# A change to a kernel

A Trainium2 kernel in raw Bass. Each change is traced through the code before it is run; then its result is given, and at the end why.

## The inputs

From the reference program:

~~~python
kernel_name = 'mk_conv_preact_d1_conv_nchw256_r4_00f009'
_drawn_inputs = setup_inputs
def setup_inputs(seed: int=0):
    np.random.seed(seed)
    _w = jnp.asarray
    def _rec_inputs():
        import jax
        import jax.numpy as jnp
        _gk = jax.random.key(seed)
        x = -0.0002091 + 1 * jax.random.normal(jax.random.fold_in(_gk, 1), (32, 64, 56, 56), jnp.float32)
        return x
    x = _rec_inputs()
    def _L0_conv_setup():
        import jax, jax.numpy as jnp
        import numpy as np
        BOUND = 1.0
        key = jax.random.key(seed)
        kx, kw = jax.random.split(key)
        x = jax.random.normal(kx, (32, 64, 56, 56), dtype=jnp.float32)
        fan_in = 64 * 3 * 3
        fan_out = 64 * 3 * 3
        std = 2.0 * np.sqrt(2.0 / (fan_in + fan_out))
        W = jax.random.normal(kw, (64, 64, 3, 3), dtype=jnp.float32) * std
        return {'x': x, 'W': W}
    _L0_conv_all = _L0_conv_setup()
    _L0_conv_in = {k: v for k, v in _L0_conv_all.items() if k in ('W',)}
    del _L0_conv_all
    return {'x': x, 'L0_conv_W': _L0_conv_in['W']}
def setup_inputs(seed=0):
    import zlib
    import numpy as np
    out = dict(_drawn_inputs(seed))
    spreads = {}
    factors = {}
    for name, (base, spread) in spreads.items():
        noise = np.random.default_rng([zlib.crc32(name.encode()), seed]).standard_normal(out[name].shape)
        drawn = base * np.exp(spread * noise) if base else spread * noise
        out[name] = jnp.asarray(drawn.astype(out[name].dtype))
    for name, factor in factors.items():
        out[name] = (out[name] * factor).astype(out[name].dtype)
    return out
~~~

## The kernel

This version passes the check below. Lines that stand in the diff are not repeated here, as marked.

~~~python
from contextlib import ExitStack
import concourse.bass as bass
from concourse import mybir
F32 = mybir.dt.float32
F16 = mybir.dt.float16
ALU = mybir.AluOpType
ACT = mybir.ActivationFunctionType
# ... lines 8 to 18 stand in the diff
    assert 2 * C == 128 and CO == C and C // GROUPS == 2 and KH == KW == 3
# ... lines 20 to 52 stand in the diff
        def sb(name, shape, dt):
            return ctx.enter_context(nc.sbuf_tensor(name, shape, dt))
# ... lines 55 to 81 stand in the diff
        ident_step = sem("ident_step")
# ... lines 83 to 443 stand in the diff
            pe.wait_ge(w_step, 2)
            for t in range(TAPS):
                for lanes in (LOW, HIGH):
                    mm = pe.matmul(psum[lanes, t // 8, (t % 8) * CO:(t % 8 + 1) * CO],
                                   w_sign[:, t, :], ident[:], start=True, stop=True)
# ... lines 449 to 487 stand in the diff
    import concourse.bacc as _bacc
    from concourse import mybir as _mybir
    from concourse.bass_utils import run_bass_kernel_spmd as _run
    nc = _bacc.Bacc("TRN2", target_bir_lowering=False, num_devices=1)
    arrays, args = {}, []
    for name in _INS:
        a = _np.ascontiguousarray(inputs[name])
        arrays[f"in_{name}_dram"] = a
        args.append(nc.dram_tensor(f"in_{name}_dram", a.shape, _mybir.dt.from_np(a.dtype), kind="ExternalInput").ap())
    shape = tuple(inputs["x"].shape)
    args.append(nc.dram_tensor("out_0_dram", shape, _mybir.dt.float32, kind="ExternalOutput").ap())
    conv_preact_kernel(nc, *args)
    r = _run(nc, [arrays], core_ids=[0])
    return r.results[0]["out_0_dram"]
~~~

## The check

Each version is built for the chip and then run in the instruction-level simulator with its race detector on. The run must end, and the outputs must be finite and agree with the reference within bounds. A version can fail by a data race, a semaphore race, a deadlock, NaN or inf, wrong values, a read of memory that it has not written, or a refusal by the build. The simulator fills memory that was never written with NaN and refuses most reads of bytes that still belong to an earlier tile.

## Change 1, to the kernel above

~~~diff
--- before.py
+++ after.py
@@ -8,11 +8,11 @@
 GROUPS = 32
 EPS = 1e-5
 SCALE = 2.0 ** 9
-XRING = 4
-ORING = 4
-TRING = 2
+XRING = 8
+HRING = 3
 NRING = 2
-WARM_UP = 25
+AHEAD = 5
+WARM_UP = 24
 def conv_preact_kernel(nc: bass.Bass, x: bass.AP, w: bass.AP, out: bass.AP):
     B, C, H, W = x.shape
     CO, _, KH, KW = w.shape
@@ -20,33 +20,21 @@
     assert (C // GROUPS) * H * W * SCALE ** 2 < 65504.0 ** 2
     PAIRS = B // 2
     HW = H * W
-    BR = 8
+    TAPS = KH * KW
+    BR = 7
     BN = BR * W
     NB = H // BR
-    TAPS = KH * KW
-    GR = [range(0, 2), range(2, 4), range(4, 6), range(6, 7)]
-    NG = len(GR)
-    PARTS = [range(0, 2), range(2, NG)]
-    NP = len(PARTS)
+    assert NB == 8 and BN <= 512
+    CUTS = [0, 15, 29, 43, 56]
+    CHUNKS = list(zip(CUTS[:-1], CUTS[1:]))
+    NC = len(CHUNKS)
+    SN = 8 * W
+    NS = HW // SN
+    PARTS = [range(0, 4), range(4, NS)]
     PARTS0 = [range(0, 2), range(2, 4), range(4, 5), range(5, 6), range(6, 7)]
-    def elements(blocks):
-        return slice(blocks[0] * BN, (blocks[-1] + 1) * BN)
-    def part_of(groups):
-        return slice(GR[groups[0]][0] * BN, (GR[groups[-1]][-1] + 1) * BN)
-    assert BN <= 512 and H % BR == 0 and GR[-1][-1] == PARTS0[-1][-1] == NB - 1
-    assert PAIRS % XRING == 0 and PAIRS > XRING and XRING % TRING == 0 and TRING == NRING
-    assert ORING == XRING
-    FIRST = [(0, 9), (9, 17), (17, 25), (25, 41), (41, 56)]
-    REST = [(0, 14), (14, 28), (28, 42), (42, 56)]
-    NF, NR = len(FIRST), len(REST)
-    POOL_B = [3, 2]
-    EARLY = [NF - 1, 2]
-    def chunks(first):
-        return FIRST if first else REST
-    def chunks_done(pair, c, first):
-        return c + 1 if first else (pair - 1) * NR + NF + c + 1
-    def chunk_of_row(row, first):
-        return next(c for c, (a, b) in enumerate(chunks(first)) if a <= row < b)
+    assert PAIRS % XRING == 0 and (PAIRS - 1) % HRING == 0
+    HI_OF_FIRST = 3
+    LO_OF_FIRST = 2
     x_pairs = x.rearrange("(n b) c h w -> n (b c) (h w)", b=2)
     out_pairs = out.rearrange("(n b) c h w -> n (b c) (h w)", b=2)
     with ExitStack() as ctx:
@@ -55,27 +43,26 @@
         def sem(name):
             return ctx.enter_context(nc.semaphore(name))
         xbuf = sb("xbuf", [128, XRING, HW], F32)
-        obuf = sb("obuf", [128, ORING, HW], F32)
         xnorm = sb("xnorm", [128, NRING, HW], F32)
-        halves = sb("halves", [128, TRING, 2, HW], F16)
+        his = sb("his", [128, HRING, HW], F16)
+        los = sb("los", [128, HRING, HW], F16)
+        moved = sb("moved", [128, 2, BN], F32)
         w_raw = sb("w_raw", [CO, C * TAPS], F32)
         w_pos = sb("w_pos", [CO, C * TAPS], F32)
         w_sign = sb("w_sign", [CO, TAPS, C], F16)
         w_taps = sb("w_taps", [128, TAPS, CO], F16)
         ident = sb("ident", [CO, CO], F16)
-        stats = sb("stats", [128, 2, NB, 6], F32)
-        own = sb("own", [128, 2], F32)
-        other = sb("other", [128, 2], F32)
-        half_mean, neg_mean, half_var, apart, within, var, std, inv, dev = [
-            sb(name, [128, 1], F32) for name in
-            ("half_mean", "neg_mean", "half_var", "apart", "within", "var", "std", "inv", "dev")]
+        stats = sb("stats", [128, 2, 2 * NS, 6], F32)
+        group = sb("group", [128, 2], F32)
+        var, std, inv, dev = [sb(name, [128, 1], F32) for name in ("var", "std", "inv", "dev")]
         coef = sb("coef", [128, XRING, 2], F32)
         zero = sb("zero", [128, 1], F32)
+        small = sb("small", [128, 1], F32)
         warm = sb("warm", [128, 1], F32)
         psum = ctx.enter_context(nc.psum_tensor("psum", [128, 8, 512], F32))
         x0_loaded = [sem(f"x0_loaded{h}") for h in range(len(PARTS0))]
-        loaded = [[sem(f"loaded{s}_{h}") for h in range(NP)] for s in range(XRING)]
-        stored = [[sem(f"stored{s}_{h}") for h in range(NP)] for s in range(ORING)]
+        loaded = [[sem(f"loaded{s}_{h}") for h in range(len(PARTS))] for s in range(XRING)]
+        stored = [[sem(f"stored{s}_{g}") for g in range(2)] for s in range(XRING)]
         last_stored = sem("last_stored")
         w_loaded = sem("w_loaded")
         w_step = sem("w_step")
@@ -83,361 +70,297 @@
         zero_ready = sem("zero_ready")
         w_turned = sem("w_turned")
         w_ready = sem("w_ready")
-        blocks_ready = sem("blocks_ready")
+        stats_ready = sem("stats_ready")
         coef_step = sem("coef_step")
-        var_ready = sem("var_ready")
+        group_ready = sem("group_ready")
         std_ready = sem("std_ready")
         coef_ready = sem("coef_ready")
-        xnorm_early = sem("xnorm_early")
+        xnorm_first = sem("xnorm_first")
         xnorm_ready = sem("xnorm_ready")
+        hi_first = sem("hi_first")
         hi_ready = sem("hi_ready")
-        hi_a_ready = sem("hi_a_ready")
-        lo_a_first = sem("lo_a_first")
-        lo_a_ready = sem("lo_a_ready")
-        lo_b_ready = sem("lo_b_ready")
+        lo_first = sem("lo_first")
+        lo_ready = sem("lo_ready")
         conv_done = sem("conv_done")
-        evacuated = sem("evacuated")
+        straight0 = sem("straight0")
+        evacuated1 = sem("evacuated1")
+        moved_ready = sem("moved_ready")
+        added = sem("added")
+        LOW, HIGH, ALL = slice(0, 64), slice(64, 128), slice(0, 128)
         def rows(t, a, b):
             return t[:, a * W:b * W].rearrange("p (h w) -> p h w", w=W)
-        def half_rows(img, slot, lanes, a, b):
-            return rows(halves[lanes, slot, img, :], a, b)
-        LOW, HIGH, ALL = slice(0, 64), slice(64, 128), slice(0, 128)
-        def loads_done(it, s):
-            return 16 * (it + 1) if s else 16 * it
-        def early_done(pair, c):
-            return sum(EARLY[:pair]) + c + 1
+        def xnorm_done(pair, c):
+            return c - 1 if pair == 0 else 2 + (pair - 1) * NC + c + 1
+        def hi_done(pair, c):
+            return max(c, 1) if pair == 0 else HI_OF_FIRST + (pair - 1) * NC + c + 1
+        def lo_done(pair, c):
+            return c - 1 if pair == 0 else LO_OF_FIRST + (pair - 1) * NC + c + 1
+        def x_blocks(lanes, s, g, odd):
+            half = xbuf[lanes, s, g * 4 * BN:(g + 1) * 4 * BN]
+            return half.rearrange("p (k o m) -> p k o m", k=2, o=2)[:, :, odd, :]
+        def psum_blocks(lanes, g, odd):
+            banks = psum[lanes, 4 * g:4 * g + 4, 0:BN]
+            return banks.rearrange("p (k o) m -> p k o m", o=2)[:, :, odd, :]
         block = ctx.enter_context(nc.Block())
         @block.sync
         def _(sp):
             sp.dma_start(w_raw[:], w.rearrange("o c h w -> o (c h w)")).then_inc(w_loaded, 16)
-            for h, blocks in enumerate(PARTS0):
-                part = elements(blocks)
+            for h, pieces in enumerate(PARTS0):
+                part = slice(pieces[0] * SN, (pieces[-1] + 1) * SN)
                 sp.dma_start(xbuf[:, 0, part], x_pairs[0][:, part]).then_inc(x0_loaded[h], 16)
-            for s in range(1, XRING):
-                for h, groups in enumerate(PARTS):
-                    part = part_of(groups)
-                    sp.dma_start(xbuf[:, s, part], x_pairs[s][:, part]).then_inc(loaded[s][h], 16)
-            def store(pair, s, groups, done):
-                sp.wait_ge(evacuated, pair * NG + groups[-1] + 1)
-                part = part_of(groups)
-                sp.dma_start(out_pairs[pair][:, part], obuf[:, s, part]).then_inc(done, 16)
-            def store_and_load(pair, it, s, first=False):
-                if not (first and s < 2):
-                    for h in range(NP):
-                        sp.wait_ge(stored[(s - 2) % ORING][h], 16 * (it + 1) if s >= 2 else 16 * it)
-                for h, groups in enumerate(PARTS):
-                    part = part_of(groups)
-                    sp.wait_ge(evacuated, pair * NG + groups[-1] + 1)
-                    sp.dma_start(xbuf[:, s, part], x_pairs[pair + XRING][:, part]).then_inc(loaded[s][h], 16)
-                    store(pair, s, groups, stored[s][h])
+            def load(pair):
+                s = pair % XRING
+                for h, pieces in enumerate(PARTS):
+                    part = slice(pieces[0] * SN, (pieces[-1] + 1) * SN)
+                    if pair >= XRING:
+                        for g in range(2):
+                            sp.wait_ge(stored[s][g], 16 * (pair // XRING))
+                    sp.dma_start(xbuf[:, s, part], x_pairs[pair][:, part]).then_inc(loaded[s][h], 16)
+            def store(pair, g):
+                s = pair % XRING
+                part = slice(g * 4 * BN, (g + 1) * 4 * BN)
+                if g == 0:
+                    sp.wait_ge(straight0, pair + 1)
+                    sp.wait_ge(added, pair + 1)
+                else:
+                    sp.wait_ge(evacuated1, 3 * (pair + 1))
+                sp.dma_start(out_pairs[pair][:, part], xbuf[:, s, part]).then_inc(stored[s][g], 16)
+            for pair in range(1, AHEAD):
+                load(pair)
+            for pair in range(PAIRS - 1):
+                if pair + AHEAD < PAIRS:
+                    load(pair + AHEAD)
+                store(pair, 0)
+                store(pair, 1)
+            last = PAIRS - 1
+            s = last % XRING
+            store(last, 0)
+            def out_blocks(lanes, odd):
+                half = out_pairs[last][lanes, 4 * BN:8 * BN]
+                return half.rearrange("p (k o m) -> p k o m", k=2, o=2)[:, :, odd, :]
+            sp.wait_ge(evacuated1, 3 * last + 1)
+            sp.dma_start(out_blocks(ALL, 0), x_blocks(ALL, s, 1, 0)).then_inc(last_stored, 16)
+            sp.wait_ge(evacuated1, 3 * last + 2)
+            sp.dma_start(out_blocks(LOW, 1), x_blocks(LOW, s, 1, 1)).then_inc(last_stored, 16)
+            sp.wait_ge(evacuated1, 3 * last + 3)
+            sp.dma_start(out_blocks(HIGH, 1), x_blocks(HIGH, s, 1, 1)).then_inc(last_stored, 16)
             for s in range(XRING):
-                store_and_load(s, 0, s, first=True)
-            with sp.Fori(1, PAIRS // XRING - 1) as it:
-                for s in range(XRING):
-                    store_and_load(it * XRING + s, it, s)
-            for s in range(XRING):
-                pair = PAIRS - XRING + s
+                sp.wait_ge(stored[s][0], 16 * (PAIRS // XRING))
                 if s < XRING - 1:
-                    for h, groups in enumerate(PARTS):
-                        store(pair, s, groups, stored[s][h])
-                else:
-                    for g in range(NG):
-                        store(pair, s, [g], last_stored)
-            sp.wait_ge(last_stored, 16 * NG)
-            for s in range(XRING):
-                for h in range(NP):
-                    pairs_stored = PAIRS // XRING - (s == XRING - 1)
-                    sp.wait_ge(stored[s][h], 16 * pairs_stored)
-        def lo_a_done(pair, c, first):
-            return chunks_done(pair, c, first) - 1
+                    sp.wait_ge(stored[s][1], 16 * (PAIRS // XRING))
+            sp.wait_ge(stored[XRING - 1][1], 16 * (PAIRS // XRING - 1))
+            sp.wait_ge(last_stored, 3 * 16)
         @block.gpsimd
         def _(pool):
             nc.gpsimd.memset(ident[:], 0.0).then_inc(ident_step, 1)
             pool.wait_ge(ident_step, 1)
             nc.gpsimd.affine_select(out=ident[:], in_=ident[:], compare_op=ALU.not_equal, fill=1.0,
                                     base=0, pattern=[[-1, CO]], channel_multiplier=1).then_inc(ident_step, 1)
-            def lo_a(pair, slot, c, first=False, early=False):
-                a, b = chunks(first)[c]
-                if early and c < EARLY[pair]:
-                    pool.wait_ge(xnorm_early, early_done(pair, c))
-                pool.wait_ge(hi_ready, chunks_done(pair, c, first))
-                nc.gpsimd.tensor_tensor(half_rows(0, slot, LOW, a, b), rows(xnorm[LOW, slot, :], a, b),
-                                        half_rows(1, slot, LOW, a, b), ALU.subtract).then_inc(lo_a_ready, 1)
-            def lo_b(pair, slot, c, first=False):
-                a, b = chunks(first)[c]
-                pool.wait_ge(lo_a_ready, lo_a_done(pair, c, first))
-                pool.wait_ge(lo_b_ready, chunks_done(pair, c - 1, first))
-                nc.gpsimd.tensor_tensor(half_rows(1, slot, LOW, a, b), rows(xnorm[HIGH, slot, :], a, b),
-                                        half_rows(1, slot, HIGH, a, b), ALU.subtract).then_inc(lo_b_ready, 1)
-            for c in range(1, NF):
-                lo_a(0, 0, c, first=True, early=True)
-                if c >= POOL_B[0]:
-                    lo_b(0, 0, c, first=True)
-            for c in range(NR):
-                lo_a(1, 1, c, early=True)
-                if c >= POOL_B[1]:
-                    lo_b(1, 1, c)
-            with pool.Fori(1, PAIRS // TRING) as it:
-                for s in range(TRING):
-                    for c in range(NR):
-                        lo_a(it * TRING + s, s, c)
+            def lo(pair, c):
+                a, b = CHUNKS[c]
+                pool.wait_ge(hi_ready, hi_done(pair, c))
+                nc.gpsimd.tensor_tensor(rows(los[:, pair % HRING, :], a, b), rows(xnorm[:, pair % NRING, :], a, b),
+                                        rows(his[:, pair % HRING, :], a, b), ALU.subtract).then_inc(lo_ready, 1)
+            def add(pair):
+                s = pair % XRING
+                pool.wait_ge(moved_ready, 2 * (pair + 1))
+                nc.gpsimd.tensor_tensor(x_blocks(ALL, s, 0, 1), moved[:], x_blocks(ALL, s, 0, 1),
+                                        ALU.add).then_inc(added, 1)
+            lo(0, 2)
+            lo(0, 3)
+            for pair in range(1, PAIRS):
+                lo(pair, 0)
+                lo(pair, 1)
+                add(pair - 1)
+                lo(pair, 2)
+                lo(pair, 3)
+            add(PAIRS - 1)
         @block.scalar
         def _(act):
             def deviation(pair):
-                act.wait_ge(var_ready, pair + 1)
-                nc.scalar.activation(std[:], var[:], ACT.Sqrt,
-                                     bias=zero[:]).then_inc(std_ready, 1)
-            def normalise(s, slot, a, b):
-                nc.scalar.activation(xnorm[:, slot, a * W:b * W], xbuf[:, s, a * W:b * W], ACT.Identity,
+                act.wait_ge(group_ready, pair + 1)
+                nc.scalar.activation(std[:], group[:, 1:2], ACT.Sqrt, bias=small[:],
+                                     scale=0.25 / SCALE ** 2).then_inc(std_ready, 1)
+            def normalise(pair, c):
+                a, b = CHUNKS[c]
+                s = pair % XRING
+                if pair >= NRING:
+                    act.wait_ge(lo_ready, lo_done(pair - NRING, NC - 1))
+                nc.scalar.activation(xnorm[:, pair % NRING, a * W:b * W], xbuf[:, s, a * W:b * W], ACT.Identity,
                                      bias=coef[:, s, 1:2], scale=coef[:, s, 0:1]).then_inc(xnorm_ready, 1)
-            def hi(slot, a, b):
-                nc.scalar.copy(half_rows(1, slot, ALL, a, b),
-                               rows(xnorm[:, slot, :], a, b)).then_inc(hi_ready, 1)
-            def hi_a(slot, a, b):
-                nc.scalar.copy(half_rows(0, slot, HIGH, a, b),
-                               rows(xnorm[LOW, slot, :], a, b)).then_inc(hi_a_ready, 1)
-            def hi_from_x(s, a, b):
-                nc.scalar.activation(half_rows(1, s, ALL, a, b), rows(xbuf[:, s, :], a, b), ACT.Identity,
-                                     bias=coef[:, s, 1:2], scale=coef[:, s, 0:1]).then_inc(hi_ready, 1)
-            def hi_a_from_x(s, a, b):
-                nc.scalar.activation(half_rows(0, s, HIGH, a, b), rows(xbuf[LOW, s, :], a, b), ACT.Identity,
-                                     bias=coef[LOW, s, 1:2], scale=coef[LOW, s, 0:1]).then_inc(hi_a_ready, 1)
-            def own_chunks_done(pair, c, first=False):
-                return chunks_done(pair, c, first) - (EARLY[0] if first else sum(EARLY))
-            act.wait_ge(zero_ready, 1)
+            def hi(pair, c):
+                a, b = CHUNKS[c]
+                if pair >= HRING:
+                    act.wait_ge(conv_done, 4 * (pair - HRING + 1))
+                act.wait_ge(xnorm_ready, xnorm_done(pair, c))
+                nc.scalar.copy(his[:, pair % HRING, a * W:b * W],
+                               xnorm[:, pair % NRING, a * W:b * W]).then_inc(hi_ready, 1)
+            def move(pair):
+                act.wait_ge(conv_done, 4 * pair + 2)
+                if pair >= 1:
+                    act.wait_ge(added, pair)
+                nc.scalar.mul(moved[LOW], psum_blocks(HIGH, 0, 1), 1.0 / SCALE).then_inc(moved_ready, 1)
+                nc.scalar.mul(moved[HIGH], psum_blocks(LOW, 0, 1), 1.0 / SCALE).then_inc(moved_ready, 1)
+            act.wait_ge(zero_ready, 2)
             nc.scalar.activation(warm[:], zero[:], ACT.Sqrt, bias=zero[:])
             act.wait_ge(w_turned, 1)
             nc.scalar.copy(w_taps[:, 0:8, :], psum[:, 0, :].rearrange("p (t o) -> p t o", o=CO)).then_inc(w_ready, 1)
             nc.scalar.copy(w_taps[:, 8, :], psum[:, 1, 0:CO]).then_inc(w_ready, 1)
             deviation(0)
             act.wait_ge(coef_ready, 2)
-            for c in range(EARLY[0]):
-                hi_from_x(0, *FIRST[c])
-                if c > 0:
-                    hi_a_from_x(0, *FIRST[c - 1])
-            normalise(0, 0, *FIRST[4])
-            hi_a_from_x(0, *FIRST[3])
-            act.wait_ge(xnorm_ready, own_chunks_done(0, 4, first=True))
-            hi(0, *FIRST[4])
-            hi_a(0, *FIRST[4])
+            a, b = CHUNKS[0]
+            nc.scalar.activation(his[:, 0, a * W:b * W], xbuf[:, 0, a * W:b * W], ACT.Identity,
+                                 bias=coef[:, 0, 1:2], scale=coef[:, 0, 0:1]).then_inc(hi_ready, 1)
+            normalise(0, 2)
+            normalise(0, 3)
+            hi(0, 2)
+            hi(0, 3)
             deviation(1)
-            act.wait_ge(coef_ready, 2 * 2)
-            hi_from_x(1, *REST[0])
-            normalise(1, 1, *REST[2])
-            hi_from_x(1, *REST[1])
-            hi_a_from_x(1, *REST[0])
-            act.wait_ge(xnorm_ready, own_chunks_done(1, 2))
-            hi(1, *REST[2])
-            hi_a_from_x(1, *REST[1])
-            normalise(1, 1, *REST[3])
-            hi_a(1, *REST[2])
-            act.wait_ge(xnorm_ready, own_chunks_done(1, 3))
-            hi(1, *REST[3])
-            hi_a(1, *REST[3])
-            def pair_after(pair, s, slot, back):
-                deviation(pair)
+            for pair in range(1, PAIRS):
                 act.wait_ge(coef_ready, 2 * (pair + 1))
-                act.wait_ge(lo_b_ready, back)
-                normalise(s, slot, *REST[0])
-                normalise(s, slot, *REST[1])
-                act.wait_ge(conv_done, (pair - TRING + 1) * NB)
-                for c in range(NR):
-                    act.wait_ge(xnorm_ready, own_chunks_done(pair, c))
-                    hi(slot, *REST[c])
-                    if c > 0:
-                        hi_a(slot, *REST[c - 1])
-                    if c + 2 < NR:
-                        normalise(s, slot, *REST[c + 2])
-                hi_a(slot, *REST[NR - 1])
-            pair_after(2, 2, 0, NF)
-            pair_after(3, 3, 1, chunks_done(1, NR - 1, False))
-            with act.Fori(1, PAIRS // XRING) as it:
-                for s in range(XRING):
-                    pair = it * XRING + s
-                    pair_after(pair, s, s % TRING, chunks_done(pair - NRING, NR - 1, False))
+                normalise(pair, 0)
+                normalise(pair, 1)
+                hi(pair, 0)
+                normalise(pair, 2)
+                hi(pair, 1)
+                move(pair - 1)
+                hi(pair, 2)
+                normalise(pair, 3)
+                if pair + 1 < PAIRS:
+                    deviation(pair + 1)
+                hi(pair, 3)
+            move(PAIRS - 1)
         @block.vector
         def _(dve):
             nc.vector.memset(zero[:], 0.0).then_inc(zero_ready, 1)
+            nc.vector.memset(small[:], EPS * 0.25 / SCALE ** 2).then_inc(zero_ready, 1)
             dve.wait_ge(w_loaded, 16)
             nc.vector.tensor_scalar(w_pos[:], w_raw[:], 0.0, -1.0, ALU.is_gt, ALU.add).then_inc(w_step, 1)
             dve.wait_ge(w_step, 1)
             nc.vector.scalar_tensor_tensor(w_sign[:], w_raw[:].rearrange("o (c t) -> o t c", t=TAPS), 0.0,
                                            w_pos[:].rearrange("o (c t) -> o t c", t=TAPS),
                                            ALU.is_ge, ALU.add).then_inc(w_step, 1)
-            def block_stats(s, blocks):
-                for n in blocks:
-                    nc.vector.bn_stats(stats[:, s % 2, n, :], xbuf[:, s, n * BN:(n + 1) * BN]).then_inc(blocks_ready, 1)
-            STEPS = 9
-            QUARTER = 0.25 / SCALE ** 2
-            def wait_blocks(pair):
-                dve.wait_ge(blocks_ready, (pair + 1) * NB)
-            def aggregate(s):
-                nc.vector.bn_aggr(own[:], stats[:, s % 2]).then_inc(coef_step, 1)
+            STEPS = 4
+            def piece_stats(pair, n):
+                s = pair % XRING
+                for h, pieces in enumerate(PARTS):
+                    if pair and n == pieces[0]:
+                        dve.wait_ge(loaded[s][h], 16 * (pair // XRING + (s > 0)))
+                nc.vector.bn_stats(stats[:, pair % 2, n, :], xbuf[:, s, n * SN:(n + 1) * SN]).then_inc(stats_ready, 1)
             def swap(pair):
+                dve.wait_ge(stats_ready, (pair + 1) * NS)
+                nc.vector.stream_shuffle(stats[:, pair % 2, NS:2 * NS, :], stats[:, pair % 2, 0:NS, :],
+                                         [i ^ 1 for i in range(32)]).then_inc(coef_step, 1)
+            def aggregate(pair):
                 dve.wait_ge(coef_step, pair * STEPS + 1)
-                nc.vector.tensor_scalar(half_mean[:], own[:, 0:1], -0.5, None, ALU.mult).then_inc(coef_step, 1)
-                nc.vector.stream_shuffle(other[:], own[:], [i ^ 1 for i in range(32)]).then_inc(coef_step, 1)
-                nc.vector.tensor_scalar(half_var[:], own[:, 1:2], 0.5 * QUARTER, EPS * QUARTER,
+                nc.vector.bn_aggr(group[:], stats[:, pair % 2]).then_inc(group_ready, 1)
+            def variance(pair):
+                dve.wait_ge(group_ready, pair + 1)
+                nc.vector.tensor_scalar(var[:], group[:, 1:2], 0.25 / SCALE ** 2, EPS * 0.25 / SCALE ** 2,
                                         ALU.mult, ALU.add).then_inc(coef_step, 1)
-            def combine(pair):
-                dve.wait_ge(coef_step, pair * STEPS + 4)
-                nc.vector.tensor_scalar(apart[:], own[:, 0:1], other[:, 0:1], 0.5 * QUARTER ** 0.5,
-                                        ALU.subtract, ALU.mult).then_inc(coef_step, 1)
-                nc.vector.tensor_scalar(within[:], other[:, 1:2], 0.5 * QUARTER, half_var[:],
-                                        ALU.mult, ALU.add).then_inc(coef_step, 1)
-                nc.vector.tensor_scalar(neg_mean[:], other[:, 0:1], -0.5, half_mean[:],
-                                        ALU.mult, ALU.add).then_inc(coef_step, 1)
-            def variance(pair):
-                dve.wait_ge(coef_step, pair * STEPS + 7)
-                nc.vector.tensor_scalar(var[:], apart[:], apart[:], within[:],
-                                        ALU.mult, ALU.add).then_inc(var_ready, 1)
             def inverse(pair):
                 dve.wait_ge(std_ready, pair + 1)
                 nc.vector.reciprocal(inv[:], std[:]).then_inc(coef_step, 1)
             def newton(pair):
-                dve.wait_ge(coef_step, pair * STEPS + 8)
+                dve.wait_ge(coef_step, pair * STEPS + 3)
                 nc.vector.tensor_scalar(dev[:], var[:], inv[:], std[:], ALU.mult, ALU.add).then_inc(coef_step, 1)
-            def scale(pair, s):
-                dve.wait_ge(coef_step, pair * STEPS + 9)
-                nc.vector.reciprocal(coef[:, s, 0:1], dev[:]).then_inc(coef_ready, 1)
-            def bias(pair, s):
+            def scale(pair):
+                dve.wait_ge(coef_step, pair * STEPS + 4)
+                nc.vector.reciprocal(coef[:, pair % XRING, 0:1], dev[:]).then_inc(coef_ready, 1)
+            def bias(pair):
                 dve.wait_ge(coef_ready, 2 * pair + 1)
-                nc.vector.tensor_scalar(coef[:, s, 1:2], neg_mean[:], coef[:, s, 0:1], None,
-                                        ALU.mult).then_inc(coef_ready, 1)
-            def normalise(s, c):
-                a, b = chunks(s == 0)[c]
-                dve.wait_ge(coef_ready, 2 * (s + 1))
-                nc.vector.tensor_scalar(xnorm[:, s, a * W:b * W], xbuf[:, s, a * W:b * W],
-                                        coef[:, s, 0:1], coef[:, s, 1:2],
-                                        ALU.mult, ALU.add).then_inc(xnorm_early, 1)
-            def lo_a_of_first():
-                a, b = FIRST[0]
-                dve.wait_ge(xnorm_early, 1)
-                dve.wait_ge(hi_ready, 1)
-                nc.vector.tensor_tensor(half_rows(0, 0, LOW, a, b), rows(xnorm[LOW, 0, :], a, b),
-                                        half_rows(1, 0, LOW, a, b), ALU.subtract).then_inc(lo_a_first, 1)
-            def lo_b(pair, slot, some, first=False):
-                a, b = chunks(first)[some[0]][0], chunks(first)[some[-1]][1]
-                dve.wait_ge(hi_ready, chunks_done(pair, some[-1], first))
-                if first and some[0] == 0:
-                    dve.wait_ge(lo_a_first, 1)
+                nc.vector.tensor_scalar(coef[:, pair % XRING, 1:2], group[:, 0:1], coef[:, pair % XRING, 0:1], -1.0,
+                                        ALU.mult, ALU.mult).then_inc(coef_ready, 1)
+            def normalise_first(c):
+                a, b = CHUNKS[c]
+                nc.vector.tensor_scalar(xnorm[:, 0, a * W:b * W], xbuf[:, 0, a * W:b * W],
+                                        coef[:, 0, 0:1], coef[:, 0, 1:2], ALU.mult, ALU.add).then_inc(xnorm_first, 1)
+            def hi_of_first(c):
+                a, b = CHUNKS[c]
+                nc.vector.tensor_scalar(his[:, 0, a * W:b * W], xbuf[:, 0, a * W:b * W],
+                                        coef[:, 0, 0:1], coef[:, 0, 1:2], ALU.mult, ALU.add).then_inc(hi_first, 1)
+            def lo_of_first(c):
+                a, b = CHUNKS[c]
+                dve.wait_ge(xnorm_first, c + 1)
+                if c == 0:
+                    dve.wait_ge(hi_ready, hi_done(0, 0))
                 else:
-                    dve.wait_ge(lo_a_ready, lo_a_done(pair, some[-1], first))
-                nc.vector.tensor_tensor(half_rows(1, slot, LOW, a, b), rows(xnorm[HIGH, slot, :], a, b),
-                                        half_rows(1, slot, HIGH, a, b), ALU.subtract).then_inc(lo_b_ready, len(some))
-            def evacuate(pair, s, g):
-                b0, n = GR[g][0], len(GR[g])
-                dve.wait_ge(conv_done, pair * NB + b0 + n)
-                x_part = xbuf[:, s, b0 * BN:(b0 + n) * BN].rearrange("p (n m) -> p n m", m=BN)
-                out_part = obuf[:, s, b0 * BN:(b0 + n) * BN].rearrange("p (n m) -> p n m", m=BN)
-                nc.vector.scalar_tensor_tensor(out_part, psum[:, b0:b0 + n, 0:BN], 1.0 / SCALE, x_part,
-                                               ALU.mult, ALU.add).then_inc(evacuated, 1)
-            def stats_of(it, s, blocks):
-                for n in blocks:
-                    for h, groups in enumerate(PARTS):
-                        if n == GR[groups[0]][0]:
-                            dve.wait_ge(loaded[s][h], loads_done(it, s))
-                    block_stats(s, [n])
-            for h, blocks in enumerate(PARTS0):
+                    dve.wait_ge(hi_first, 1)
+                nc.vector.tensor_tensor(rows(los[:, 0, :], a, b), rows(xnorm[:, 0, :], a, b),
+                                        rows(his[:, 0, :], a, b), ALU.subtract).then_inc(lo_first, 1)
+            def evacuate(pair, g, lanes, of, odd, done):
+                xs = x_blocks(lanes, pair % XRING, g, odd)
+                nc.vector.scalar_tensor_tensor(xs, psum_blocks(of, g, odd), 1.0 / SCALE, xs,
+                                               ALU.mult, ALU.add).then_inc(done, 1)
+            def evacuate0(pair):
+                dve.wait_ge(conv_done, 4 * pair + 2)
+                evacuate(pair, 0, ALL, ALL, 0, straight0)
+            def evacuate1(pair, k):
+                dve.wait_ge(conv_done, 4 * pair + 4)
+                lanes, of, odd = [(ALL, ALL, 0), (LOW, HIGH, 1), (HIGH, LOW, 1)][k]
+                evacuate(pair, 1, lanes, of, odd, evacuated1)
+            for h, pieces in enumerate(PARTS0):
                 dve.wait_ge(x0_loaded[h], 16)
-                block_stats(0, blocks)
-            wait_blocks(0)
+                for n in pieces:
+                    piece_stats(0, n)
+            swap(0)
             aggregate(0)
-            swap(0)
-            combine(0)
             variance(0)
             inverse(0)
             newton(0)
-            scale(0, 0)
-            bias(0, 0)
-            normalise(0, 0)
-            normalise(0, 1)
-            lo_a_of_first()
-            lo_b(0, 0, [0], first=True)
-            normalise(0, 2)
-            normalise(0, 3)
-            lo_b(0, 0, [1], first=True)
-            stats_of(0, 1, [0, 1])
-            lo_b(0, 0, [2], first=True)
-            stats_of(0, 1, [2, 3, 4, 5, 6])
-            wait_blocks(1)
+            scale(0)
+            bias(0)
+            dve.wait_ge(coef_ready, 2)
+            normalise_first(0)
+            hi_of_first(1)
+            normalise_first(1)
+            lo_of_first(0)
+            lo_of_first(1)
+            for n in range(NS):
+                piece_stats(1, n)
+            swap(1)
             aggregate(1)
-            swap(1)
-            combine(1)
+            piece_stats(2, 0)
             variance(1)
-            stats_of(0, 2, [0])
             inverse(1)
+            piece_stats(2, 1)
             newton(1)
-            stats_of(0, 2, [1])
-            scale(1, 1)
-            bias(1, 1)
-            for c in range(EARLY[1]):
-                normalise(1, c)
-            stats_of(0, 2, [2])
-            evacuate(0, 0, 0)
-            stats_of(0, 2, [3])
-            lo_b(1, 1, [0])
-            stats_of(0, 2, [4])
-            lo_b(1, 1, [1])
-            stats_of(0, 2, [5, 6])
-            wait_blocks(2)
-            aggregate(2)
-            evacuate(0, 0, 1)
-            swap(2)
-            combine(2)
-            variance(2)
-            stats_of(0, 3, [0])
-            inverse(2)
-            newton(2)
-            scale(2, 2)
-            bias(2, 2)
-            evacuate(0, 0, 2)
-            stats_of(0, 3, [1, 2])
-            evacuate(0, 0, 3)
-            stats_of(0, 3, [3, 4, 5, 6])
-            def pair_step(it, s, lo, coefs, blocks):
-                pair = it * XRING + s
-                slot1, slot2, slot3 = (s + 1) % TRING, (s + 2) % XRING, (s + 3) % XRING
-                turn3 = it + (s + 3) // XRING
-                def next_lo(c):
-                    if lo:
-                        lo_b(pair + 1, slot1, [c])
-                def after_next(step, *args):
-                    if coefs:
-                        step(*args)
-                def third(*some):
-                    if blocks:
-                        stats_of(turn3, slot3, some)
-                if not blocks:
-                    for h in range(NP):
-                        dve.wait_ge(stored[s][h], 16 * it)
-                after_next(wait_blocks, pair + 2)
-                evacuate(pair, s, 0)
-                after_next(aggregate, slot2)
-                next_lo(0)
-                after_next(swap, pair + 2)
-                third(0)
-                after_next(combine, pair + 2)
-                next_lo(1)
-                after_next(variance, pair + 2)
-                third(1)
-                evacuate(pair, s, 1)
-                after_next(inverse, pair + 2)
-                third(2)
-                after_next(newton, pair + 2)
-                next_lo(2)
-                after_next(scale, pair + 2, slot2)
-                next_lo(3)
-                after_next(bias, pair + 2, slot2)
-                evacuate(pair, s, 2)
-                third(3)
-                evacuate(pair, s, 3)
-                third(4, 5, 6)
-            with dve.Fori(0, PAIRS // XRING - 1) as it:
-                for p in range(1, XRING + 1):
-                    pair_step(it + p // XRING, p % XRING, True, True, True)
-            for s in range(1, XRING):
-                pair_step(PAIRS // XRING - 1, s, s + 1 < XRING, s + 2 < XRING, False)
+            scale(1)
+            bias(1)
+            evacuate0(0)
+            for n in range(2, NS):
+                piece_stats(2, n)
+            for pair in range(1, PAIRS):
+                nxt = pair + 1 < PAIRS
+                after = pair + 2 < PAIRS
+                if nxt:
+                    swap(pair + 1)
+                evacuate1(pair - 1, 0)
+                if nxt:
+                    aggregate(pair + 1)
+                evacuate1(pair - 1, 1)
+                if nxt:
+                    variance(pair + 1)
+                evacuate1(pair - 1, 2)
+                if after:
+                    piece_stats(pair + 2, 0)
+                if nxt:
+                    inverse(pair + 1)
+                if after:
+                    piece_stats(pair + 2, 1)
+                if nxt:
+                    newton(pair + 1)
+                    scale(pair + 1)
+                    bias(pair + 1)
+                if after:
+                    for n in range(2, 5):
+                        piece_stats(pair + 2, n)
+                evacuate0(pair)
+                if after:
+                    for n in range(5, NS):
+                        piece_stats(pair + 2, n)
+            for k in range(3):
+                evacuate1(PAIRS - 1, k)
         @block.tensor
         def _(pe):
             pe.wait_ge(ident_step, 2)
@@ -449,39 +372,60 @@
             mm.then_inc(w_turned, 1)
             pe.wait_ge(w_ready, 2)
             for _ in range(WARM_UP):
-                for cols in (LOW, HIGH):
-                    pe.matmul(psum[cols, 7, 0:7 * CO], w_taps[:, 0, :],
-                              w_taps[:, 0:7, :].rearrange("p t o -> p (t o)"), start=True, stop=True)
-            ORDER = sorted(range(TAPS), key=lambda t: (abs(t // KW - 1), abs(t % KW - 1)))
-            def convolve(pair, slot, first=False, banks_used=True):
-                for n in range(NB):
-                    last_row = min((n + 1) * BR, H - 1)
-                    c = chunk_of_row(last_row, first)
-                    if n == 0 or c != chunk_of_row(min(n * BR, H - 1), first):
-                        pe.wait_ge(hi_a_ready, chunks_done(pair, c, first))
-                        if first and c == 0:
-                            pe.wait_ge(lo_a_first, 1)
+                for lanes, cols, bank in ((LOW, LOW, 4), (LOW, HIGH, 5), (HIGH, LOW, 6), (HIGH, HIGH, 7)):
+                    pe.matmul(psum[cols, bank, 0:BN], w_taps[lanes, 0, :],
+                              w_taps[lanes, 0:7, 0:56].rearrange("p t o -> p t o"), start=True, stop=True)
+            ORDER = sorted(range(TAPS), key=lambda t: (abs(t // KW - 1) + abs(t % KW - 1), t))
+            def products(slot, half, g, k, t, start, stop):
+                dy, dx = t // KW - 1, t % KW - 1
+                left, right = max(0, -dx), min(W, W - dx)
+                first = 4 * g + 2 * k
+                other = 4 * g + 2 - 2 * k
+                for lanes, cols, n in ((LOW, LOW, first), (HIGH, HIGH, other),
+                                       (LOW, HIGH, first + 1), (HIGH, LOW, other + 1)):
+                    a, b = max(n * BR, -dy), min((n + 1) * BR, H - dy)
+                    outs = psum[cols, n, 0:BN].rearrange("p (h w) -> p h w", w=W)
+                    mm = pe.matmul(outs[:, a - n * BR:b - n * BR, left:right], w_taps[lanes, t, :],
+                                   rows(half[lanes, slot, :], a + dy, b + dy)[:, :, left + dx:right + dx],
+                                   start=start, stop=stop)
+                return mm
+            def phase(slot, g, k):
+                for i, t in enumerate(ORDER):
+                    products(slot, his, g, k, t, i == 0, False)
+            def phase_lo(slot, g, k):
+                for i, t in enumerate(reversed(ORDER)):
+                    mm = products(slot, los, g, k, t, False, i == TAPS - 1)
+                mm.then_inc(conv_done, 1)
+            for g in range(2):
+                if g == 0:
+                    pe.wait_ge(hi_ready, hi_done(0, 0))
+                    pe.wait_ge(hi_first, 1)
+                else:
+                    pe.wait_ge(hi_ready, hi_done(0, 3))
+                for k in range(2):
+                    phase(0, g, k)
+                    if k == 0 and g == 0:
+                        pe.wait_ge(lo_first, 2)
+                    elif k == 0:
+                        pe.wait_ge(lo_ready, lo_done(0, 3))
+                    phase_lo(0, g, k)
+            with pe.Fori(0, (PAIRS - 1) // HRING) as it:
+                for j in range(HRING):
+                    pair = it * HRING + (1 + j)
+                    for g in range(2):
+                        pe.wait_ge(hi_ready, pair * NC + (HI_OF_FIRST - NC + 2 * g + 2))
+                        if g == 0:
+                            pe.wait_ge(straight0, pair)
+                            pe.wait_ge(moved_ready, pair * 2)
                         else:
-                            pe.wait_ge(lo_a_ready, lo_a_done(pair, c, first))
-                        pe.wait_ge(lo_b_ready, chunks_done(pair, c, first))
-                    if banks_used and n in [g[0] for g in GR]:
-                        g = [g[0] for g in GR].index(n)
-                        pe.wait_ge(evacuated, (pair - 1) * NG + g + 1)
-                    for k, t in enumerate(ORDER):
-                        dy, dx = t // KW - 1, t % KW - 1
-                        a, b = max(n * BR, -dy), min((n + 1) * BR, H - dy)
-                        left, right = max(0, -dx), min(W, W - dx)
-                        for img, cols in enumerate((LOW, HIGH)):
-                            outs = psum[cols, n, 0:BN].rearrange("p (h w) -> p h w", w=W)
-                            mm = pe.matmul(outs[:, a - n * BR:b - n * BR, left:right], w_taps[:, t, :],
-                                           half_rows(img, slot, ALL, a + dy, b + dy)[:, :, left + dx:right + dx],
-                                           start=(k == 0), stop=(k == TAPS - 1))
-                    mm.then_inc(conv_done, 1)
-            convolve(0, 0, first=True, banks_used=False)
-            convolve(1, 1)
-            with pe.Fori(1, PAIRS // TRING) as it:
-                for s in range(TRING):
-                    convolve(it * TRING + s, s)
+                            pe.wait_ge(evacuated1, pair * 3)
+                        pe.wait_ge(w_ready, 2)
+                        for k in range(2):
+                            phase((1 + j) % HRING, g, k)
+                            if k == 0:
+                                pe.wait_ge(lo_ready, pair * NC + (LO_OF_FIRST - NC + 2 * g + 2))
+                                pe.wait_ge(w_ready, 2)
+                            phase_lo((1 + j) % HRING, g, k)
 _INS = ["x", "L0_conv_W"]
 def kernel(**inputs):
     import numpy as _np
~~~

### Trace

1. The diff, in order.
- Constants: XRING 8, HRING 3, NRING 2, AHEAD 5, WARM_UP 24. BR 7, BN 392, NB 8, chunks 0/15/29/43/56, bn pieces SN 448 and NS 7.
- Buffers: `obuf` and `halves` go. `his`, `los`, `moved`, `group` and `small` come. `stats` grows to 14 entries per slot.
- Semaphores: `straight0`, `evacuated1`, `moved_ready`, `added`, `hi_first`, `lo_first`, `xnorm_first`, `stats_ready`, `group_ready`.
- Sync: loads five pairs ahead; stores come from `xbuf`.
- Pool: `lo`, `add`. Scalar: `deviation`, `normalise`, `hi`, `move`. Vector: a new statistics chain and in-place evacuation.
- PE: 64-row by 64-column tiles, hi and lo products separate, loop of 5 trips by 3 pairs.

2. Shapes and space. PAIRS = 16, so `PAIRS % XRING == 0` and 15 % 3 = 0. 56/7 = 8 and 3136/448 = 7. Per partition: xbuf 100352, xnorm 25088, his and los 18816 each, moved 3136, weights about 7 KB, stats 672. That is near 174 KB, well under the usable space. PSUM stays at 8 banks.

3. Statistics. `swap` copies entries 0–6 of partition i^1 into 7–13, and `bn_aggr` then covers both channels of a group. Does `STEPS = 4` match? coef_step receives swap, variance, inverse, newton: aggregate waits 4p+1, newton 4p+3, scale 4p+4. It matches. `swap` waits stats_ready 7(p+1); before swap(2), pieces of pairs 0, 1 and 2 give exactly 21. The piece for pair p+2 overwrites slot p%2 only after aggregate(p), whose completion variance(p) awaited through group_ready.
Values, with v the variance plus EPS: var = v/(4S²), std = √v/(2S), dev = var/std + std = √v/S, so coef = S/√v. Bias is −mean·coef. Both are right.

4. Can `group` or `std` be overwritten early? aggregate(p+1) follows inverse(p), which waited on std_ready p+1, so ACT has read group. deviation(p+1) waits group_ready p+2, issued after newton(p), whose completion scale(p) awaited. Closed.

5. First pair. ACT makes hi chunk 0 (hi_ready 1), then chunks 2 and 3 (2, 3). `hi_done(0,c) = max(c,1)` gives 1, 2, 3. DVE makes hi chunk 1 (hi_first 1), xnorm chunks 0 and 1, lo chunks 0 and 1 (lo_first 2). Pool makes lo chunks 2 and 3 (lo_ready 1, 2). PE g=0 needs rows 0–28, and chunk 1 ends at 29; it waits hi_ready 1, hi_first 1, lo_first 2. g=1 needs rows 27–55 and waits hi_ready 3, lo_ready 2. Every byte has a writer.

6. Later pairs in the PE loop. Pair 1, g=0 waits hi_ready 4+1 = 5 = hi_done(1,1), and lo_ready 4 = lo_done(1,1). g=1 waits 7 and 6, chunk 3 of each. Pair 7: hi 29 and 31; hi_done(7,1) = 3+24+2 = 29. Pair 15: hi 63; hi_done(15,3) = 3+56+4 = 63. Slot `(1 + j) % HRING` equals pair % 3.

7. Ring reuse. hi(3,c) waits conv_done 4, all of pair 0, so PE has read `his[0]` and `los[0]`. Pool's lo(3,c) waits on hi(3,c) and inherits that. normalise(2,0) overwrites xnorm[0], whose chunks 0 and 1 DVE read in `lo_of_first`, while the written wait `lo_done(0,3)` = 2 counts only Pool. Is DVE's read ordered? ACT ran move(0) earlier, waiting conv_done 2, and PE reached that only after lo_first 2. That closes it.

8. In-place output. evacuate0(p) writes blocks 0 and 2, and `add(p)` blocks 1 and 3, all within rows 0–27. ACT reads those rows in chunks 0 and 1, and conv_done 4p+2 required both hi chunks. evacuate1 writes rows 28–55 after 4p+4, which required chunk 3. Each hi follows its normalise through xnorm_ready. All statistics preceded coef_ready.

9. Where do the products land? Image 0 goes from row tile LOW: even blocks to LOW columns, odd blocks to HIGH. Image 1 goes even to HIGH, odd to LOW. evacuate1 uses (LOW,HIGH,1) and (HIGH,LOW,1); `move` crosses likewise into `moved`. The assignments agree. The crossed DVE operation has one SBUF and one PSUM tensor input, so the Trainium skill's quadrant hang for two SBUF inputs does not apply. Pool touches only SBUF.

10. Accumulation. The first tap of ORDER is t=4, covering the full block, with start=True; 17 further products add to it. The Trainium skill (PSUM) says `first_mm` clears the bank only on the quadrants written. In bank 0, k=0 opens LOW and k=1 opens HIGH, so neither clears the other.

11. Row-tile collisions. k=0, g=0: LOW rows write banks 0 and 1, HIGH rows 2 and 3; k=1 swaps them. Can two row tiles share a bank × quadrant? LOW columns of even banks always come from LOW rows and of odd banks from HIGH rows; HIGH columns the reverse. During convolution never. At the k change one bank may be touched in different quadrants. The measured collision in the skill is per bank × quadrant, though its vendor quotation forbids the whole bank across row tiles, so some risk remains. Warm-up writes bank 6 LOW columns from HIGH rows, and later LOW rows write it, but 144 matmuls of g=0 stand between, and matmuls complete in program order.

12. PSUM reuse. Pair p g=0 waits straight0 p and moved_ready 2p; g=1 waits evacuated1 3p. ACT reads banks 1 and 3 while DVE reads 0 and 2, and PE is then on 4–7. The early ACT weight copies of banks 0 and 1 are covered by w_ready 2. `moved` is reused only after `added` ≥ p.

13. DMA counts. load(8) waits stored[0][0] and [0][1] at 16, issued at p=0 and awaited at p=3. Statistics wait: pair 8 on loaded[0] 16, pair 9 on loaded[1] 32; pair 0 used x0_loaded, so they match. At the end slot 7 has g=0 twice (32), g=1 once (16), and last_stored 48. One transfer per semaphore is in flight.

14. Deadlock? DVE trip p: evacuate1(p-1) needs PE pair p-1, which needs hi and lo chunk 3 of p-1; Pool reaches that after add(p-2), fed by move(p-2). inverse(p+1) needs ACT's deviation(p+1), which follows move(p-1) and needs aggregate(p+1), already issued. evacuate0(p) needs hi and lo chunk 1 of p, evacuate0(p-1) and move(p-1). The statistics of p+2 need load(p+2), issued at p-3. In trip 1 all are present; in trip 15 `nxt` and `after` are false. No cycle.

15. Builder. Warm-up gives output [64, 392] and a moving operand [64, 7, 56]: 392 elements each, but different ranks. The Trainium skill does not say whether ranks must agree. Operand starts at 0 or 64 are legal tile positions, and 392 fits a bank.

16. Weighing. No certain fault follows. The riskiest new access is the in-place write to `xbuf` while ACT normalises from it, closed by `dve.wait_ge(conv_done, 4 * pair + 2)` with PE's hi_ready wait. What is left is the bank sharing at the k change and the warm-up's ranks. A pass is forecast.

Verdict before the run: it passes the check (chance of passing: 80 in 100).

### Result

The version failed with a data race.

~~~text
PsumBankConflict: PSUM bank conflict (core 0): PE WRITE(psum) and the earlier PE WRITE(psum) both use PSUM bank 6, partitions 0-31, and nothing orders them: the earlier instruction is PE instruction #113 and engine PE is only synchronized with PE instructions through #18. PSUM collision: two Tensor Engine matmuls from different row tiles (stationary operands at SBUF partitions 64 and 0, tiling mode 64x64) write the same PSUM bank quadrant (partitions 0-63 and 0-63) without ordering. The PE array runs different row tiles of one tiling mode concurrently; on trn2 this is NRT error 1004 (PSUM_COLLISION) at 4 or more fp32 columns per matmul and silently wrong sums at 1-2 columns.
Prior Instruction I-1431 :  PE Matmult out=[dt.float32@psum_set+3072:[[4096, 64], [1, 392]]] in=[dt.float16@w_taps_set+36864:[[576, 64], [64, 7], [1, 56]], dt.float16@w_taps_set+36864:[[576, 64], [1, 64]]] start_tensor_calc=True stop_tensor_calc=True tile_size=(64, 64) tile_position=(64, 0) 
Current Instruction I-1654 :  PE Matmult out=[dt.float32@psum_set+3072:[[4096, 64], [1, 392]]] in=[dt.float16@his_set+2352:[[9408, 64], [1, 392]], dt.float16@w_taps_set+256:[[576, 64], [1, 64]]] start_tensor_calc=True stop_tensor_calc=False tile_size=(64, 64) tile_position=(0, 0) 
~~~

## Trying a fix

Step 11 found it: prior #113 is the last round's `(HIGH, LOW, 6)`, and the current matmul is pair 0's g=1, k=1, n=6 from LOW. Synchronization stops at #18, the final weight turn. `(HIGH, HIGH, 7)` has the same slip; exchanging their banks cures both.

~~~diff
--- before.py
+++ after.py
@@ -373,5 +373,5 @@
             pe.wait_ge(w_ready, 2)
             for _ in range(WARM_UP):
-                for lanes, cols, bank in ((LOW, LOW, 4), (LOW, HIGH, 5), (HIGH, LOW, 6), (HIGH, HIGH, 7)):
+                for lanes, cols, bank in ((LOW, LOW, 4), (LOW, HIGH, 5), (HIGH, LOW, 7), (HIGH, HIGH, 6)):
                     pe.matmul(psum[cols, bank, 0:BN], w_taps[lanes, 0, :],
                               w_taps[lanes, 0:7, 0:56].rearrange("p t o -> p t o"), start=True, stop=True)
~~~

Each warm-up bank half now has the row tile that the convolution gives it: HIGH rows write bank 6 HIGH and bank 7 LOW. Queue order then suffices, and the earlier weight turns remain covered by `w_ready`. No count or space changes. The run stopped in pair 0, so a later fault in the rings or the in-place output may still be hidden; the traced waits make a pass likely. Chance of passing: 80 in 100.

The patched version passed the check.

The pass confirms the cause: with banks 6 and 7 exchanged, each bank × quadrant has one row tile from the warm-up on. That cures the conflict without an added wait, though the patched version was not run on a chip. No run tested the `(HIGH, HIGH, 7)` slip alone.

## Why change 1 failed

By the Trainium skill (PSUM), writes from two row tiles of one tiling mode to one bank × quadrant need synchronisation. Before the change, warm-up and convolution used all 128 rows, hence one row tile; the 64-row weight turn was covered by `w_ready`.

On the chip, 217 matmuls lie between the pair, 54 on the earlier one's tile. By the skill, matmuls start and finish in program order, so harm is unlikely; not run on a chip.

The trace in hindsight. Step 11 let the pair go because "144 matmuls of g=0 stand between, and matmuls complete in program order". It took completion order as the ordering that the check demands, although the skill's row-tile warning asks software to synchronise these writes. The 144 of g=0 are not all that lie between: g=1, k=0 adds 72 and the last warm-up matmul one, hence 217.

The same step missed `(HIGH, HIGH, 7)`. Its own finding, that LOW columns of even banks and HIGH columns of odd banks come from LOW rows, set against the four warm-up tuples shows two mismatches. Step 16 then left the warm-up's banks out of the remaining risks; of the warm-up it named only the ranks.

Step 13's "One transfer per semaphore is in flight" is false for `last_stored`, which can have three; only the total of 48 is awaited, so it is harmless. Step 8's "Each hi follows its normalise through xnorm_ready" is false for chunks 0 and 1 of pair 0, whose hi comes straight from `xbuf`, chunk 1 on DVE; PE waits for both through `hi_ready` and `hi_first` before `conv_done` can reach 2, so this too is harmless.

To carry over. When matmuls are split into row tiles, list the row tile that writes each bank × quadrant, with warm-up and setup matmuls included. Where two row tiles of one tiling mode share one, look for a wait or an explicit drain that covers the earlier write, since PE program order does not satisfy this check.
